# A change to a kernel

A Trainium2 kernel in raw Bass for eight cores. Each change is traced through the code before it is run; then its result is given, and at the end why.

## The inputs

From the reference program:

~~~python
kernel_name = 'mk_sandwich_d1_jaxref_2048_8c7254'
def setup_inputs(seed: int = 0):
    np.random.seed(seed)
    _w = jnp.asarray
    def _L0_attn_setup():
        import jax, jax.numpy as jnp
        import numpy as np
        HIDDEN = 2048
        HEADS = 16
        HEAD_DIM = HIDDEN // HEADS
        NEG = -10000000000.0
        key = jax.random.key(seed)
        k1, k2, k3 = jax.random.split(key, 3)
        x = jax.random.normal(k1, (2, 2048, HIDDEN), dtype=jnp.float32)
        w_qkv = jax.random.normal(k2, (HIDDEN, 3 * HIDDEN), dtype=jnp.float32) / np.sqrt(HIDDEN)
        w_out = jax.random.normal(k3, (HIDDEN, HIDDEN), dtype=jnp.float32) / np.sqrt(HIDDEN)
        return {'x': x, 'w_qkv': w_qkv, 'w_out': w_out}
    _L0_attn_in = _L0_attn_setup()
    def _L0_ffn_setup():
        import jax, jax.numpy as jnp
        import numpy as np
        NUM_EXPERTS = 8
        RANK = 16
        TOP_K = 2
        SCALING = 32.0 / RANK
        IN_F = 2048
        OUT_F = 2048
        key = jax.random.key(seed)
        k1, k2, k3, k4, k5 = jax.random.split(key, 5)
        B, T = (4, 2048)
        x = jax.random.normal(k1, (B, T, IN_F), dtype=jnp.float32)
        bound_w = 1.0 / np.sqrt(IN_F)
        weight = jax.random.uniform(k2, (OUT_F, IN_F), jnp.float32, -bound_w, bound_w)
        lora_A = jax.random.uniform(k3, (NUM_EXPERTS, RANK, IN_F), jnp.float32, -bound_w, bound_w)
        lora_B = 0.02 * jax.random.normal(k4, (NUM_EXPERTS, OUT_F, RANK), dtype=jnp.float32)
        router_w = jax.random.uniform(k5, (NUM_EXPERTS, IN_F), jnp.float32, -bound_w, bound_w)
        return {'x': x, 'weight': weight, 'lora_A': lora_A, 'lora_B': lora_B, 'router_w': router_w}
    _L0_ffn_in = _L0_ffn_setup()
    _d = {
        "L0_attn_x": _L0_attn_in["x"],
        "L0_attn_w_qkv": _L0_attn_in["w_qkv"],
        "L0_attn_w_out": _L0_attn_in["w_out"],
        "L0_ffn_weight": _L0_ffn_in["weight"],
        "L0_ffn_lora_A": _L0_ffn_in["lora_A"],
        "L0_ffn_lora_B": _L0_ffn_in["lora_B"],
        "L0_ffn_router_w": _L0_ffn_in["router_w"],
    }
    _x0 = _d["L0_attn_x"]
    _d["L0_attn_x"] = jax.random.normal(jax.random.fold_in(jax.random.key(seed), 1), (8, 2048, 2048), dtype=_x0.dtype)
    del _x0
    return _d
~~~

## The kernel

This version passes the check below. Parts that the changes do not touch are left out, as marked.

~~~python
import numpy as np
import ml_dtypes
import concourse.bass as bass
import concourse.mybir as mybir
from concourse.bass_utils import run_bass_kernel_spmd
from contextlib import ExitStack
F32 = mybir.dt.float32
BF16 = mybir.dt.bfloat16
U8 = mybir.dt.uint8
AF = mybir.ActivationFunctionType
ALU = mybir.AluOpType
S = 2048
D = 2048
H = 16
NT = 16
NCH = 16
NU = 32
EXP_BIAS = -20.0
EPS = 1e-5
QSCALE = float(1.0 / np.sqrt(128.0))
# ... lines 21 to 23 left out
KRING = 6
ATOMS = 24
QBLK = {0: 0, 4: 1}
KBLK = {1: 0, 5: 1}
# ... lines 28 to 30 left out
FIRST = [0]
for _u in range(NU):
    FIRST.append(FIRST[-1] + n_steps(_u))
NSLOT = FIRST[NU]
def slot_of(u, j):
    qb = u % 4
    per = 2 * qb + 2
    a, k = divmod(j, per)
    kinds = [("D0", 4 * qb), ("D1", 4 * qb + 2)]
    pairs = [("P", i) for i in range(0, 4 * qb, 2)]
    seq = pairs[:1] + kinds + pairs[1:]
    return a, seq[k][0], seq[k][1], k == 0, k == per - 1
def tiles_of(kind, i):
    if kind == "P":
        return ((i, 0, 0), (i + 1, 512, 0))
    if kind == "D0":
        return ((i, 0, 0), (i + 1, 512, 1))
    return ((i, 0, 2), (i + 1, 256, 3))
def closes(u, j, m, q):
    per = 2 * (u % 4) + 2
    for k in range(j, j - j % per + per):
        a, kind, i, first, last = slot_of(u, k)
        for n, (key, place, q0) in enumerate(tiles_of(kind, i)):
            for r in range(q0, 4):
# ... lines 55 to 68 stand in the diff
    while g >= FIRST[u + 1]:
        u += 1
    return u, g - FIRST[u]
def masks_before(g):
    n = 0
    for k in range(g):
        u, j = unit_step(k)
        if slot_of(u, j)[1] != "P":
            n += 1
    return n
# ... lines 79 to 86 stand in the diff
        self.mv = nc.alloc_semaphore(kind + "_mv")
        self.ln = nc.alloc_semaphore(kind + "_ln")
        self.rstd = nc.alloc_semaphore(kind + "_rstd")
        self.nmr = nc.alloc_semaphore(kind + "_nmr")
def build_program():
    nc = bass.Bass("TRN2", target_bir_lowering=False,
                   dynamic_dma_scratch_size=16384)
    x_in = nc.dram_tensor("x", [S, D], F32, kind="ExternalInput").ap()
    wqkv = nc.dram_tensor("wqkv", [8, NPIECE, 128, 2048], F32, kind="ExternalInput").ap()
    w_out = nc.dram_tensor("w_out", [D, D], F32, kind="ExternalInput").ap()
    weightT = nc.dram_tensor("weightT", [D, D], F32, kind="ExternalInput").ap()
    at_in = nc.dram_tensor("at", [128, NCH * 136], F32, kind="ExternalInput").ap()
    bflat_in = nc.dram_tensor("bflat", [128, D], F32, kind="ExternalInput").ap()
    x2_d = nc.dram_tensor("x2_d", [S, D], F32, kind="Internal").ap()
    out = nc.dram_tensor("out", [S, D], F32, kind="ExternalOutput").ap()
# ... lines 102 to 105 left out
        np.eye(128, dtype=ml_dtypes.bfloat16).view(np.uint8),
        np.triu(np.ones((128, 128))).astype(ml_dtypes.bfloat16).view(np.uint8),
        cvals.view(np.uint8)], axis=1)
# ... lines 109 to 117 stand in the diff
    ld_sat = sem("ld_sat")
    ld_sbf = sem("ld_sbf")
    ld_xr = [sem("ld_xr0"), sem("ld_xr1")]
# ... lines 121 to 125 left out
    L1, L2, L3, L4 = [LnSems(nc, k) for k in ("ln1", "ln2", "ln3", "ln4")]
    dve_xln = sem("dve_xln")
    act_xln = sem("act_xln")
    pe_xt = sem("pe_xt")
# ... lines 130 to 139 stand in the diff
    act_exp = sem("act_exp")
    dve_mask = sem("dve_mask")
    pe_av = sem("pe_av")
    dve_rcp = sem("dve_rcp")
    dve_att = sem("dve_att")
# ... lines 145 to 160 left out
    def at(name, shape, dtype, offset):
        return nc.alloc_sbuf_tensor_at(name, shape, dtype, offset=base + offset)
    XT = at("XT", [128, 32768], BF16, 0)
    AT = at("AT", [128, 32768], BF16, 65536)
    WR = at("WR", [128, 8 * 2048], BF16, 131072)
    KR = at("KR", [128, 2 * KRING * 512], BF16, 163840)
    VR = at("VR", [128, KRING * 4 * 258], BF16, 176128)
    QR = at("QR", [128, 2 * 2 * 512], BF16, 188512)
    EX = at("EX", [128, ERING * 1024], BF16, 192608)
    AS = at("AS", [128, 4 * 512], BF16, 202848)
# ... lines 171 to 173 left out
    srcp = at("srcp", [128, 8], F32, 212608)
# ... lines 175 to 177 left out
    sat = at("sat", [128, NCH * 136], BF16, 184320)
# ... lines 179 to 189 left out
    with ExitStack() as ph:
        P_s = ph.enter_context(nc.psum_tensor("P_s", [128, 2048], F32))
        P_O = ph.enter_context(nc.psum_tensor("P_O", [128, 1024], F32))
        P_j = ph.enter_context(nc.psum_tensor("P_j", [128, 1024], F32))
# ... lines 194 to 197 left out
    with ExitStack() as ph:
        P_f1 = ph.enter_context(nc.psum_tensor("P_f1", [128, 1024], F32))
        P_f2 = ph.enter_context(nc.psum_tensor("P_f2", [128, 1024], F32))
        P_x = ph.enter_context(nc.psum_tensor("P_x", [128, 512], F32))
        P_u = ph.enter_context(nc.psum_tensor("P_u", [128, 512], F32))
        P_f0 = ph.enter_context(nc.psum_tensor("P_f0", [128, 1024], F32))
    sid = cbuf[:, 0:256].bitcast(BF16)
    stri = cbuf[:, 256:512].bitcast(BF16)
    scon = cbuf[:, 512:544].bitcast(F32)
    EBIAS = scon[:, 0:1]
    EPSC = scon[:, 1:2]
    xT4 = XT[:].rearrange("p (q c f) -> p q c f", q=4, c=16)
# ... lines 210 to 232 left out
    def x_slot(t):
        k = t % 4 if 4 <= t < 8 else 4 + t % 4
        return xio[:, 2048 * k:2048 * k + 2048]
    def xln(t):
        if t < 12:
            return XT[:, 24576 + 2048 * (t % 4):24576 + 2048 * (t % 4) + 2048]
        return WR[:, 2048 * (6 + t % 2):2048 * (6 + t % 2) + 2048]
    def piece(p, k):
        s = (NPIECE * p + k) % WRING
        return WR[:, 2048 * s:2048 * s + 2048]
    def kt(u, a, i):
        r = (4 * (u // 4) + i // 4) % KRING
        o = (a * KRING + r) * 512 + 128 * (i % 4)
        return KR[:, o:o + 128]
    def vt(u, a, i):
        r = (4 * (u // 4) + i // 4) % KRING
        o = (r * 4 + i % 4) * 258 + 129 * a
        return VR[:, o:o + 129]
    def qt(u, a, o):
        c = ((u % 2) * 2 + a) * 512
        return QR[:, c + o:c + 512]
    def ex(g):
        return EX[:, 1024 * (g % ERING):1024 * (g % ERING) + 1024]
    def o_acc(k):
        o = 512 * (k // 2) + 129 * (k % 2)
        return P_O[:, o:o + 129]
    def o_view(first, inner):
        whole = P_O[:]
# ... lines 261 to 272 stand in the diff
        s.dma_start(out=cbuf[:], in_=consts_t.ap()).then_inc(ld_c, 16)
        def load_x(t):
            if t >= 8:
# ... lines 276 to 302 stand in the diff
                s.wait_ge(dve_att, n + 1)
                s.dma_start_transpose(out=aT4[:, 4 * (u % 4):4 * (u % 4) + 4, 2 * (u // 4) + a, :],
                                      in_=AS[:, 512 * (n % 4):512 * (n % 4) + 512]
                                      ).then_inc(ld_att[n % 4], 16)
        def load_xr(t):
            if t < 2:
                s.wait_ge(pe_av, NSLOT)
# ... lines 310 to 312 left out
            s.dma_start(out=xr[:, 2048 * (t % 2):2048 * (t % 2) + 2048],
                        in_=x_in[128 * t:128 * t + 128, :]).then_inc(ld_xr[t % 2], 16)
        load_xr(0)
        load_xr(1)
        for t in range(NT):
# ... lines 318 to 323 left out
            if t + 2 < NT:
# ... lines 325 to 331 left out
        s.wait_ge(act_xln2, NT)
        s.wait_ge(pe_o, 2 * NT)
        for t in range(3):
            load_x2(t)
        for t in range(NT - 1):
            s.wait_ge(dve_out, t + 1)
            s.dma_start(out=out[128 * t:128 * t + 128, :], in_=x2_slot(t)).then_inc(st_out[t % 4], 16)
            if t + 3 < NT:
                load_x2(t + 3)
        t = NT - 1
        for f in range(4):
            s.wait_ge(dve_out, NT + f)
# ... lines 344 to 348 left out
    def pool_program(g):
        def load_w(p, k):
            s = (NPIECE * p + k) % WRING
            g.dma_start(out=piece(p, k), in_=wqkv[p, k],
                        max_dma_last_dim=2048).then_inc(ld_w[s], 16)
        def load_wo(c, n, k):
            for i in range(n):
                g.dma_start(out=wo_chunk(c + i), in_=w_out[128 * (c + i):128 * (c + i) + 128, :],
                            max_dma_last_dim=2048).then_inc(ld_wo[k], 16)
        def load_wt(c, n, k):
# ... lines 359 to 371 stand in the diff
                    g.wait_ge(pe_pb, blk(4 * (p - 1) + 3, (0, 1, 3, 3)[k - 2]))
                load_w(p, k)
            if p == 1:
                g.dma_start(out=sbf[:], in_=bflat_in, max_dma_last_dim=2048).then_inc(ld_sbf, 16)
        g.wait_ge(pe_pb, blk(27, 5))
        load_wo(12, 2, 3)
        for q in range(3):
            g.wait_ge(pe_pb, blk(28 + q, 5))
            load_wo(4 * q, 4, q)
        g.wait_ge(pe_pb, blk(31, 5))
        load_wo(14, 2, 4)
        load_wt(0, 8, 0)
        g.wait_ge(pe_av, NSLOT)
        g.wait_ge(dve_att, 2 * NU)
        for k in range(4):
            g.wait_ge(ld_att[k], 16 * 16)
# ... lines 388 to 391 left out
    def vec_bn(v, L, n, srcs, k):
        for i, src in enumerate(srcs):
            ins = v.bn_stats(st(k, 6 * i, 6), src)
        ins.then_inc(L.bn, 1)
        v.wait_ge(L.bn, n + 1)
        v.bn_aggr(st(k, 24, 2), st(k, 0, 24)).then_inc(L.mv, 1)
    def vec_nmr(v, L, n, k):
        v.wait_ge(L.rstd, n + 1)
        v.tensor_scalar(st(k, 28), st(k, 24), st(k, 27), -1.0, ALU.mult, ALU.mult).then_inc(L.nmr, 1)
# ... lines 401 to 407 stand in the diff
        def tile_norm(t):
# ... lines 409 to 417 stand in the diff
        def tile_copy(t):
# ... lines 419 to 438 stand in the diff
        tile_copy(0)
        tile_norm(1)
        tile_stats(2)
        tile_copy(1)
        tile_norm(2)
        tile_stats(3)
        tile_copy(2)
        tile_norm(3)
        tile_copy(3)
        tile_stats(4)
        tile_norm(4)
        tile_stats(5)
        tile_norm(5)
        tile_copy(4)
        tile_stats(6)
# ... lines 454 to 522 stand in the diff
        att_copy(2 * NU - 1, NSLOT - 1)
        for t in range(NT):
            k = t % 2
# ... lines 526 to 530 left out
            for i in range(2):
                c = 2048 * k + 1024 * i
                ins = v.scalar_tensor_tensor(xr[:, c:c + 1024], hv[i], st(k, 27), xr[:, c:c + 1024],
                                             ALU.mult, ALU.add)
            ins.then_inc(dve_x2, 1)
# ... lines 536 to 538 left out
        def route(t):
# ... lines 540 to 544 left out
            v.tensor_scalar(snm[:, 0:1], stop8[:, 0:1], -1.0, None, ALU.mult).then_inc(dve_r, 1)
# ... lines 546 to 548 left out
            v.tensor_tensor(sw8[:], se8[:], ssel[:], ALU.mult).then_inc(dve_r, 1)
# ... lines 550 to 552 left out
            v.reciprocal(snm[:, 2:3], snm[:, 1:2]).then_inc(dve_r, 1)
            v.wait_ge(dve_r, 7 * t + 6)
            v.tensor_scalar(sw8[:], sw8[:], snm[:, 2:3], 2.0, ALU.mult, ALU.mult).then_inc(dve_r, 1)
# ... lines 556 to 559 left out
            wb = bass.AP(w.tensor, w.offset, [list(w.ap[0]), [1, 8], [0, 16]])
            v.tensor_tensor(su[:].rearrange("p (e r) -> p e r", r=16),
                            ax.rearrange("p (e r) -> p e r", r=16), wb, ALU.mult).then_inc(dve_u, 1)
# ... lines 563 to 568 left out
        def ff_stats(t, f):
            v.wait_ge(pe_q, 4 * t + f + 1)
            ins = v.bn_stats(st(t % 2, 6 * f, 6), ff_bank(t, f))
            if f == 3:
                ins.then_inc(L4.bn, 1)
                v.wait_ge(L4.bn, t + 1)
                v.bn_aggr(st(t % 2, 24, 2), st(t % 2, 0, 24)).then_inc(L4.mv, 1)
# ... lines 576 to 581 left out
        v.wait_ge(pe_av, NSLOT)
# ... lines 583 to 586 left out
        for t in range(NT):
# ... lines 588 to 590 left out
            if 1 <= t < NT - 1:
# ... lines 592 to 594 left out
            if 1 <= t < NT - 1:
                u_copy(t + 1)
            ff_stats(t, 3)
        t = NT - 1
        for f in range(4):
            v.wait_ge(act_x2s, f + 1)
            x2q = x2_slot(t)[:, 512 * f:512 * f + 512]
            v.scalar_tensor_tensor(x2q, ff_bank(t, f), st(t % 2, 27), x2q,
                                   ALU.mult, ALU.add).then_inc(dve_out, 1)
    def act_rstd(a, L, n, k):
        a.wait_ge(L.mv, n + 1)
        a.activation(st(k, 26), st(k, 25), AF.Ln, bias=EPSC, scale=1.0).then_inc(L.ln, 1)
        a.wait_ge(L.ln, n + 1)
        a.activation(st(k, 27), st(k, 26), AF.Exp, scale=-0.5).then_inc(L.rstd, 1)
# ... lines 609 to 620 stand in the diff
        def tile_copy(t):
            a.wait_ge(pe_xt, 2 * t + 2)
# ... lines 623 to 668 stand in the diff
            a.wait_ge(pe_s, g + 1)
            if g >= ERING:
# ... lines 671 to 689 stand in the diff
            a.wait_ge(ld_xr[k], 16 * (t // 2 + 1))
            a.activation(xr[:, 2048 * k:2048 * k + 2048], xr[:, 2048 * k:2048 * k + 2048], AF.Identity,
                         bias=st(k, 28), scale=1.0).then_inc(act_xs, 1)
            act_rstd(a, L3, t, 2 + k)
            if t >= 1:
                a.wait_ge(ld_x2T, 16 * t)
            a.activation(xln2[:], xr[:, 2048 * k:2048 * k + 2048], AF.Identity,
                         bias=st(2 + k, 28), scale=st(2 + k, 27)).then_inc(act_xln2, 1)
        def route(t):
            a.wait_ge(dve_r, 7 * t + 3)
            a.activation(se8[:], P_x[:, 0:8], AF.Exp, bias=snm[:, 0:1],
                         scale=1.0).then_inc(act_e8, 1)
        def ff_norm(t, f):
# ... lines 703 to 705 left out
            a.activation(sff[:, c:c + 512], ff_bank(t, f), AF.Identity, bias=st(t % 2, 28),
                         scale=st(t % 2, 27)).then_inc(act_ff, 1)
        route(0)
        route(1)
        for t in range(NT - 1):
            if 1 <= t:
                route(t + 1)
            act_rstd(a, L4, t, t % 2)
            for f in range(4):
                ff_norm(t, f)
        t = NT - 1
        act_rstd(a, L4, t, t % 2)
        a.wait_ge(ld_x2[t % 4], 16 * (t // 4 + 1))
        for f in range(4):
            x2q = x2_slot(t)[:, 512 * f:512 * f + 512]
# ... lines 721 to 729 stand in the diff
                if c == norm_cut(t) // 128:
                    pe.wait_ge(act_xln, t + 1)
                ins = pe.transpose(xTt[t % 2][:, 128 * c:128 * c + 128],
# ... lines 733 to 799 stand in the diff
                        pe.wait_ge(ld_w[w % WRING], 16 * (w // WRING + 1))
            if b in WPIECE:
                w = piece(p, WPIECE[b])
                for c in range(4 * q, 4 * q + 4):
                    ins = pe.matmul(bank, w[:, 128 * c:128 * c + 128], xT4[:, qb, c, :],
                                    start=(c == 0), stop=(c == 15))
            else:
                t = 2 * (b - 2) + q // 2
                for c in range(8 * (q % 2), 8 * (q % 2) + 8):
                    w = piece(p, 2 + c // 8)
                    ins = pe.matmul(bank[:, 256 * (q // 2):256 * (q // 2) + 256],
                                    xT4[:, qb, c, 128 * t:128 * t + 128],
                                    w[:, 256 * (c % 8):256 * (c % 8) + 256],
# ... lines 813 to 830 stand in the diff
                n = 512 - 128 * q0
                c = 1024 * (g % 2) + place
                ins = pe.matmul(P_s[:, c:c + n], kt(u, a, key), qt(u, a, 128 * q0),
                                start=True, stop=True)
            ins.then_inc(pe_s, 1)
        def values(u, j):
            g = FIRST[u] + j
            a, kind, i, first, last = slot_of(u, j)
            pe.wait_ge(act_exp, g + 1)
            if first and 2 * u + a >= 1:
                pe.wait_ge(dve_att, 2 * u + a)
            if kind != "P":
# ... lines 843 to 852 stand in the diff
                    c = place + 128 * (q - q0)
                    ins = pe.matmul(o_acc(q), e[:, c:c + 128], vt(u, a, key),
                                    start=(first and m == 0 and q % 2 == 0),
                                    stop=closes(u, j, m, q))
            ins.then_inc(pe_av, 1)
        def wait_att(qb):
            for n in (56 + 2 * qb, 57 + 2 * qb):
                pe.wait_ge(ld_att[n % 4], 16 * (n // 4 + 1))
        def out_half(t, h, c0, c1):
            acc = halves(t)[h]
            for c in range(c0, c1):
# ... lines 864 to 866 left out
                for f in range(2):
                    ins = pe.matmul(acc[:, 512 * f:512 * f + 512], aT4[:, t, c, :],
                                    wo_chunk(c)[:, 1024 * h + 512 * f:1024 * h + 512 * f + 512],
                                    start=(c == 0), stop=(c == 15))
            return ins
# ... lines 872 to 902 stand in the diff
                for k in range(ahead):
                    proj(u + 1, k)
                if g + 2 < NSLOT:
                    pe.wait_ge(act_exp, g + 1)
# ... lines 907 to 916 stand in the diff
                    if j == 0:
                        pe.wait_ge(dve_ev, blk(NU - 1, 5))
                        wait_att(0)
                    ins = out_half(0, 0, j, j + 1)
        ins.then_inc(pe_o, 1)
        values(NU - 1, n_steps(NU - 1) - 1)
        out_half(0, 1, 0, 16).then_inc(pe_o, 1)
        pe.wait_ge(dve_att, 2 * NU)
        for t in range(1, NT):
# ... lines 926 to 929 left out
            if t < NT - 1:
                for h in range(2):
                    out_half(t, h, 0, 16).then_inc(pe_o, 1)
            else:
                for c in range(NCH):
                    for h in range(2):
                        ins = out_half(t, h, c, c + 1)
                    if c == 3:
                        ins.then_inc(pe_wofree, 1)
                    elif c == 15:
                        ins.then_inc(pe_o, 2)
        def aux(t):
# ... lines 942 to 944 left out
            for c in range(NCH):
                ins = pe.matmul(P_x[:, 0:136], aT4[:, t, c, :], sat[:, 136 * c:136 * c + 136],
                                start=(c == 0), stop=(c == 15))
            ins.then_inc(pe_aux, 1)
# ... lines 949 to 954 left out
        def turn_u(t):
# ... lines 956 to 958 left out
            pe.transpose(P_u[:, 0:64].bitcast(BF16), su[:], sid).then_inc(pe_u, 1)
# ... lines 960 to 964 left out
        pe.wait_ge(dve_x2, NT - 1)
# ... lines 966 to 970 left out
        pe.wait_ge(dve_x2, NT)
# ... lines 972 to 986 left out
        for t in range(1, NT):
            for f in range(4):
# ... lines 989 to 993 left out
                if f == 0 and 1 <= t < NT - 1:
                    aux(t + 1)
                if f == 2 and 1 <= t < NT - 1:
# ... lines 997 to 1009 left out
def kernel(L0_attn_x, L0_attn_w_qkv, L0_attn_w_out, L0_ffn_weight,
# ... lines 1011 to 1025 left out
    at_a = np.concatenate([
        np.asarray(L0_ffn_router_w, np.float32).T,
        np.asarray(L0_ffn_lora_A, np.float32).reshape(128, D).T], axis=1)
    at_a = np.ascontiguousarray(at_a.reshape(16, 128, 136).transpose(1, 0, 2).reshape(128, 16 * 136))
    bflat_a = np.ascontiguousarray(
        np.asarray(L0_ffn_lora_B, np.float32).transpose(0, 2, 1).reshape(128, D))
# ... lines 1032 to 1041 left out
~~~

## The check

Each version is built for the chip and then run in the instruction-level simulator with its race detector on. The run must end, and the outputs must be finite and agree with the reference within bounds. A version can fail by a data race, a semaphore race, a deadlock, NaN or inf, wrong values, a read of memory that it has not written, or a refusal by the build. The simulator fills memory that was never written with NaN and refuses most reads of bytes that still belong to an earlier tile.

## Change 1, to the kernel above

~~~diff
--- before.py
+++ after.py
@@ -55,14 +55,49 @@
                 if r // 2 == q // 2 and (k, n, r) > (j, m, q):
                     return False
     return True
-LEAD = [("V", 0, 0), ("V", 0, 1), ("V", 0, 2), ("V", 0, 3), ("K", 0, 0), ("Q", 0, 0), ("K", 1, 0), ("Q", 1, 0)]
-LEAD_PIECE = {("Q", 0): 0, ("K", 0): 1, ("Q", 1): 4, ("K", 1): 5}
-NL = len(LEAD)
-PAIRS = [("V", 0, 0), ("K", 0, 0), ("Q", 0, 0), ("K", 1, 0), ("Q", 1, 0),
-         ("K", 0, 1), ("Q", 0, 1), ("V", 0, 1), ("K", 1, 1), ("Q", 1, 1)]
-NPB = len(PAIRS)
+NPT = 8
+CUT = (1024, 1024, 1024, 1024, 512, 512, 512, 512, 512, 512, 512, 512, 512, 512, 512, 512)
+GROUPS = [
+    (0, "V", 0, 0, 1, 0, "A"),
+    (0, "V", 0, 1, 1, 1, "A"),
+    (0, "V", 0, 2, 1, 2, "A"),
+    (0, "V", 0, 3, 1, 3, "A"),
+    (0, "K", 0, 0, 4, 0, "A"),
+    (0, "Q", 0, 0, 4, 1, "A"),
+    (0, "K", 1, 0, 4, 2, "A"),
+    (0, "Q", 1, 0, 4, 3, "A"),
+    (1, "V", 0, 0, 2, 0, "D"),
+    (1, "K", 0, 0, 2, 1, "D"),
+    (1, "Q", 0, 0, 2, 2, "D"),
+    (1, "K", 1, 0, 2, 3, "D"),
+    (1, "Q", 1, 0, 2, 0, "D"),
+    (1, "K", 0, 2, 2, 1, "D"),
+    (1, "Q", 0, 2, 2, 0, "D"),
+    (1, "V", 0, 2, 2, 1, "D"),
+    (1, "K", 1, 2, 2, 0, "D"),
+    (1, "Q", 1, 2, 2, 1, "D"),
+    (2, "V", 0, 0, 2, 0, "D"),
+    (2, "K", 0, 0, 2, 1, "D"),
+    (2, "Q", 0, 0, 2, 0, "D"),
+    (2, "K", 1, 0, 2, 1, "D"),
+    (2, "Q", 1, 0, 2, 0, "D"),
+    (2, "K", 0, 2, 2, 1, "D"),
+    (2, "Q", 0, 2, 2, 0, "D"),
+    (2, "V", 0, 2, 2, 1, "D"),
+    (2, "K", 1, 2, 2, 0, "D"),
+    (2, "Q", 1, 2, 2, 1, "D"),
+]
+PIECE = {("Q", 0): 0, ("K", 0): 1, ("Q", 1): 4, ("K", 1): 5}
+def evacuated(pick):
+    done = {"D": 0, "A": 0}
+    need = {"D": 0, "A": 0}
+    for i, g in enumerate(GROUPS):
+        done[g[6]] += 1
+        if pick(i, g):
+            need[g[6]] = done[g[6]]
+    return need
 def blk(u, b):
-    return 6 * (u - 2) + b + 1
+    return 6 * (u - 3) + b + 1
 WIDTH = {"P": 1024, "D0": 896, "D1": 384}
 def unit_step(g):
     u = 0
@@ -79,8 +114,6 @@
 def atoms_after(u, j):
     g = n_steps(u)
     return range(ATOMS * j // g, ATOMS * (j + 1) // g)
-def pairs_after(j):
-    return (5, 6) if j == 0 else (6 + j,)
 class LnSems:
     def __init__(self, nc, kind):
         self.bn = nc.alloc_semaphore(kind + "_bn")
@@ -109,9 +142,9 @@
     consts_t = nc.inline_tensor(np.ascontiguousarray(cpack), "consts")
     sem = nc.alloc_semaphore
     ld_c = sem("ld_c")
-    ld_x = [sem("ld_x%d" % k) for k in range(8)]
+    ld_x = [sem("ld_x%d" % k) for k in range(NT)]
     ld_w = [sem("ld_w%d" % k) for k in range(WRING)]
-    ld_xT = [sem("ld_xT0"), sem("ld_xT1")]
+    ld_xT = [sem("ld_xT%d" % k) for k in range(NT)]
     ld_att = [sem("ld_att%d" % k) for k in range(4)]
     ld_wo = [sem("ld_wo%d" % k) for k in range(5)]
     ld_wt = [sem("ld_wt%d" % k) for k in range(4)]
@@ -130,10 +163,9 @@
     dve_xt = sem("dve_xt")
     act_xt = sem("act_xt")
     dve_vones = sem("dve_vones")
-    pe_lead = sem("pe_lead")
-    act_lead = sem("act_lead")
-    pe_pair = sem("pe_pair")
-    dve_pair = sem("dve_pair")
+    pe_group = sem("pe_group")
+    act_group = sem("act_group")
+    dve_group = sem("dve_group")
     pe_pb = sem("pe_pb")
     dve_ev = sem("dve_ev")
     pe_s = sem("pe_s")
@@ -261,12 +293,41 @@
         return bass.AP(whole.tensor, whole.offset + first,
                        [list(whole.ap[0]), [512, 2], [129, 2]] + inner)
     def norm_cut(t):
-        return 1024 if t < 4 else 512
-    def lead_bank(l):
-        return (P_j, P_O)[l % 4 // 2][:, 512 * (l % 2):512 * (l % 2) + 512]
+        return CUT[t]
+    def group_bank(i):
+        k = GROUPS[i][5]
+        return (P_j, P_O)[k // 2][:, 512 * (k % 2):512 * (k % 2) + 512]
+    def group_copy(e, i):
+        u, what, h, t, n, _, _ = GROUPS[i]
+        bank = group_bank(i)
+        e.wait_ge(pe_group, i + 1)
+        if what == "V":
+            o = (4 * u + t) * 258
+            out = VR[:, o:o + 258 * n].rearrange("p (k f) -> p k f", f=129)[:, :, 0:128]
+            src = bank[:, 0:256 * n].rearrange("p (k f) -> p k f", f=128)
+        elif what == "K":
+            o = (h * KRING + u) * 512 + 128 * t
+            out = KR[:, o:o + 128 * n]
+            src = bank[:, 0:128 * n]
+        else:
+            out = qt(u, h, 128 * t)[:, 0:128 * n]
+            src = bank[:, 0:128 * n]
+        return out, src, QSCALE if what == "Q" else 1.0
     def ff_bank(t, f):
         n = (4 * t + f) % 6
         return (P_f0, P_f1, P_f2)[n // 2][:, 512 * (n % 2):512 * (n % 2) + 512]
+    def wait_group(e, pick):
+        need = evacuated(pick)
+        if need["D"]:
+            e.wait_ge(dve_group, need["D"])
+        if need["A"]:
+            e.wait_ge(act_group, need["A"])
+    def wait_turned(e, t):
+        if t < NPT:
+            e.wait_ge(dve_xt, t + 1)
+            e.wait_ge(act_xt, t + 1)
+        else:
+            e.wait_ge(ld_xT[t], 16)
     def st(k, i, n=1):
         return sst[:, 32 * k + i:32 * k + i + n]
     def sync_program(s):
@@ -276,27 +337,41 @@
                 f = t - 8 if t < 12 else t - 4
                 s.wait_ge(dve_xln, f + 1)
                 s.wait_ge(act_xln, f + 1)
-            s.dma_start(out=x_slot(t), in_=x_in[128 * t:128 * t + 128, :]).then_inc(ld_x[t % 8], 16)
+            s.dma_start(out=x_slot(t), in_=x_in[128 * t:128 * t + 128, :]).then_inc(ld_x[t], 16)
         def turn_x(t):
             s.wait_ge(dve_xln, t + 1)
             s.wait_ge(act_xln, t + 1)
             if t == 12:
-                s.wait_ge(ld_xT[0], 16 * 2)
-                s.wait_ge(ld_xT[1], 16 * 2)
+                for k in range(NPT, 12):
+                    s.wait_ge(ld_xT[k], 16)
             s.dma_start_transpose(out=xT4[:, t // 4, :, 128 * (t % 4):128 * (t % 4) + 128],
-                                  in_=xln(t)).then_inc(ld_xT[t % 2], 16)
-        for t in range(4):
-            load_x(t)
+                                  in_=xln(t)).then_inc(ld_xT[t], 16)
+        load_x(0)
+        load_x(1)
+        load_x(2)
+        load_x(3)
         s.wait_ge(ld_w[1], 16)
         load_x(4)
         load_x(5)
         s.wait_ge(ld_w[5], 16)
-        for t in range(6, 12):
-            load_x(t)
-        for t in range(8, NT):
-            turn_x(t)
-            if t + 4 < NT:
-                load_x(t + 4)
+        load_x(6)
+        load_x(7)
+        load_x(8)
+        load_x(9)
+        load_x(10)
+        load_x(11)
+        turn_x(8)
+        load_x(12)
+        turn_x(9)
+        load_x(13)
+        turn_x(10)
+        load_x(14)
+        turn_x(11)
+        load_x(15)
+        turn_x(12)
+        turn_x(13)
+        turn_x(14)
+        turn_x(15)
         for u in range(NU):
             for a in range(2):
                 n = 2 * u + a
@@ -359,13 +434,17 @@
             for i in range(n):
                 g.dma_start(out=wt_chunk(c + i), in_=weightT[128 * (c + i):128 * (c + i) + 128, :],
                             max_dma_last_dim=2048).then_inc(ld_wt[k], 16)
-        for k in (2, 3, 1, 0, 5, 4):
-            load_w(0, k)
+        load_w(0, 2)
+        load_w(0, 3)
+        load_w(0, 1)
+        load_w(0, 0)
+        load_w(0, 5)
+        load_w(0, 4)
         for p in range(1, 8):
             for k in range(NPIECE):
                 if p == 1 and k < 2:
-                    g.wait_ge(ld_xT[0], 16 * 4)
-                    g.wait_ge(ld_xT[1], 16 * 4)
+                    for t in range(max(NPT, 12), NT):
+                        g.wait_ge(ld_xT[t], 16)
                 elif k < 2:
                     g.wait_ge(pe_pb, blk(4 * (p - 2) + 3, k + 4))
                 else:
@@ -401,7 +480,7 @@
     def vector_program(v):
         v.memset(VR[:].rearrange("p (k f) -> p k f", f=129)[:, :, 128:129], 1.0).then_inc(dve_vones, 1)
         def tile_stats(t):
-            v.wait_ge(ld_x[t % 8], 16 * (t // 8 + 1))
+            v.wait_ge(ld_x[t], 16)
             if t >= 8:
                 v.wait_ge(act_xln, t - 7)
             vec_bn(v, L1, t, [x_slot(t)[:, 512 * i:512 * i + 512] for i in range(4)], t % 8)
@@ -409,9 +488,11 @@
             vec_nmr(v, L1, t, t % 8)
             v.wait_ge(L1.nmr, t + 1)
             if t >= 14:
-                v.wait_ge(ld_xT[t % 2], 16 * ((t - 8) // 2))
+                v.wait_ge(ld_xT[t - 2], 16)
+            elif 4 <= t < 12 and t - 4 < NPT:
+                v.wait_ge(pe_xt, 2 * (t - 3))
             elif 4 <= t < 12:
-                v.wait_ge(pe_xt, 2 * (t - 3))
+                v.wait_ge(ld_xT[t - 4], 16)
             n = norm_cut(t)
             v.tensor_scalar(xln(t)[:, 0:n], x_slot(t)[:, 0:n],
                             st(t % 8, 27), st(t % 8, 28), ALU.mult, ALU.add).then_inc(dve_xln, 1)
@@ -419,20 +500,47 @@
             v.wait_ge(pe_xt, 2 * t + 1)
             v.tensor_copy(xT4[:, t // 4, 0:8, 128 * (t % 4):128 * (t % 4) + 128],
                           xTt[t % 2][:, 0:1024].rearrange("p (c f) -> p c f", f=128)).then_inc(dve_xt, 1)
-        def pair_copy(i):
-            what, h, r = PAIRS[i]
-            bank = lead_bank(i) if i < 5 else P_j[:, 512 * (i % 2):512 * (i % 2) + 512]
-            v.wait_ge(pe_pair, i + 1)
-            if what == "V":
-                o = (4 + 2 * r) * 258
+        def evac(i):
+            out, src, scale = group_copy(v, i)
+            if GROUPS[i][1] == "Q":
+                v.tensor_scalar(out, src, scale, None, ALU.mult).then_inc(dve_group, 1)
+            else:
+                v.tensor_copy(out, src).then_inc(dve_group, 1)
+        def block_copy(u, b):
+            n = 6 * u + b
+            bank = P_j[:, 512 * (n % 2):512 * (n % 2) + 512]
+            v.wait_ge(pe_pb, blk(u, b))
+            if b in QBLK:
+                v.tensor_scalar(qt(u, QBLK[b], 0), bank, QSCALE, None, ALU.mult).then_inc(dve_ev, 1)
+            elif b in KBLK:
+                o = (KBLK[b] * KRING + u % KRING) * 512
+                v.tensor_copy(KR[:, o:o + 512], bank).then_inc(dve_ev, 1)
+            else:
+                o = ((u % KRING) * 4 + 2 * (b - 2)) * 258
                 v.tensor_copy(VR[:, o:o + 516].rearrange("p (k f) -> p k f", f=129)[:, :, 0:128],
-                              bank.rearrange("p (k f) -> p k f", f=128)).then_inc(dve_pair, 1)
-            elif what == "K":
-                o = (h * KRING + 1) * 512 + 256 * r
-                v.tensor_copy(KR[:, o:o + 256], bank[:, 0:256]).then_inc(dve_pair, 1)
-            else:
-                v.tensor_scalar(qt(1, h, 256 * r)[:, 0:256], bank[:, 0:256], QSCALE, None,
-                                ALU.mult).then_inc(dve_pair, 1)
+                              bank.rearrange("p (k f) -> p k f", f=128)).then_inc(dve_ev, 1)
+        def att_copy(n, g):
+            a = n % 2
+            r = srcp[:, 4 * a:4 * a + 4]
+            v.wait_ge(pe_av, g + 1)
+            v.reciprocal(r.rearrange("p (k f) -> p k f", f=2), o_view(128, [])).then_inc(dve_rcp, 1)
+            v.wait_ge(dve_rcp, n + 1)
+            if n >= 4:
+                v.wait_ge(ld_att[n % 4], 16 * (n // 4))
+            rb = bass.AP(r.tensor, r.offset, [list(r.ap[0]), [2, 2], [1, 2], [0, 128]])
+            v.tensor_tensor(AS[:, 512 * (n % 4):512 * (n % 4) + 512]
+                            .rearrange("p (k m f) -> p k m f", k=2, m=2),
+                            o_view(0, [[1, 128]]), rb, ALU.mult).then_inc(dve_att, 1)
+        def mask(u, j):
+            g = FIRST[u] + j
+            a, kind, i, first, last = slot_of(u, j)
+            e = ex(g)
+            two = e[:, 0:768]
+            diag = bass.AP(two.tensor, two.offset,
+                           [list(two.ap[0]), [tiles_of(kind, i)[1][1], 2], [1, 128]])
+            v.wait_ge(act_exp, g + 1)
+            v.tensor_tensor(diag, diag, stri[:].unsqueeze(1).broadcast_to([128, 2, 128]),
+                            ALU.mult).then_inc(dve_mask, 1)
         tile_stats(0)
         tile_norm(0)
         tile_stats(1)
@@ -454,69 +562,65 @@
         tile_copy(5)
         tile_norm(6)
         tile_stats(7)
-        pair_copy(0)
+        evac(8)
         tile_norm(7)
-        pair_copy(1)
+        evac(9)
         tile_copy(6)
         tile_stats(8)
-        pair_copy(2)
+        evac(10)
         tile_norm(8)
         tile_copy(7)
-        pair_copy(3)
+        evac(11)
         tile_stats(9)
-        pair_copy(4)
+        evac(12)
         tile_norm(9)
-        def block_copy(u, b):
-            n = 6 * u + b
-            bank = P_j[:, 512 * (n % 2):512 * (n % 2) + 512]
-            v.wait_ge(pe_pb, blk(u, b))
-            if b in QBLK:
-                v.tensor_scalar(qt(u, QBLK[b], 0), bank, QSCALE, None, ALU.mult).then_inc(dve_ev, 1)
-            elif b in KBLK:
-                o = (KBLK[b] * KRING + u % KRING) * 512
-                v.tensor_copy(KR[:, o:o + 512], bank).then_inc(dve_ev, 1)
-            else:
-                o = ((u % KRING) * 4 + 2 * (b - 2)) * 258
-                v.tensor_copy(VR[:, o:o + 516].rearrange("p (k f) -> p k f", f=129)[:, :, 0:128],
-                              bank.rearrange("p (k f) -> p k f", f=128)).then_inc(dve_ev, 1)
-            if u == 2 and 1 <= b < 5:
-                tile_norm(12 + b - 1)
-            if u == 2 and b < 4:
-                tile_stats(12 + b)
-        def att_copy(n, g):
-            a = n % 2
-            r = srcp[:, 4 * a:4 * a + 4]
-            v.wait_ge(pe_av, g + 1)
-            v.reciprocal(r.rearrange("p (k f) -> p k f", f=2), o_view(128, [])).then_inc(dve_rcp, 1)
-            v.wait_ge(dve_rcp, n + 1)
-            if n >= 4:
-                v.wait_ge(ld_att[n % 4], 16 * (n // 4))
-            rb = bass.AP(r.tensor, r.offset, [list(r.ap[0]), [2, 2], [1, 2], [0, 128]])
-            v.tensor_tensor(AS[:, 512 * (n % 4):512 * (n % 4) + 512]
-                            .rearrange("p (k m f) -> p k m f", k=2, m=2),
-                            o_view(0, [[1, 128]]), rb, ALU.mult).then_inc(dve_att, 1)
-        for u in range(NU):
+        mask(0, 0)
+        tile_stats(10)
+        evac(13)
+        mask(0, 1)
+        tile_norm(10)
+        evac(14)
+        att_copy(0, 1)
+        tile_stats(11)
+        mask(0, 2)
+        evac(15)
+        tile_norm(11)
+        mask(0, 3)
+        evac(16)
+        att_copy(1, 3)
+        evac(17)
+        tile_stats(12)
+        mask(1, 1)
+        evac(18)
+        tile_norm(12)
+        mask(1, 2)
+        evac(19)
+        tile_stats(13)
+        evac(20)
+        tile_norm(13)
+        att_copy(2, 7)
+        mask(1, 5)
+        evac(21)
+        tile_stats(14)
+        mask(1, 6)
+        evac(22)
+        tile_norm(14)
+        tile_stats(15)
+        evac(23)
+        evac(24)
+        tile_norm(15)
+        evac(25)
+        evac(26)
+        evac(27)
+        for u in range(2, NU):
             for j in range(n_steps(u)):
                 g = FIRST[u] + j
                 a, kind, i, first, last = slot_of(u, j)
                 if kind != "P":
-                    e = ex(g)
-                    two = e[:, 0:768]
-                    diag = bass.AP(two.tensor, two.offset,
-                                   [list(two.ap[0]), [tiles_of(kind, i)[1][1], 2], [1, 128]])
-                    v.wait_ge(act_exp, g + 1)
-                    v.tensor_tensor(diag, diag, stri[:].unsqueeze(1).broadcast_to([128, 2, 128]),
-                                    ALU.mult).then_inc(dve_mask, 1)
+                    mask(u, j)
                 if first and g >= 1:
                     att_copy(2 * u + a - 1, g - 1)
-                if u == 0:
-                    if j < 2:
-                        tile_stats(10 + j)
-                    for i in pairs_after(j):
-                        pair_copy(i)
-                    if 1 <= j < 3:
-                        tile_norm(9 + j)
-                elif u + 1 < NU:
+                if u + 1 < NU:
                     for k in atoms_after(u, j):
                         if k % 4 == 3:
                             block_copy(u + 1, k // 4)
@@ -609,12 +713,15 @@
         a.wait_ge(L.nmr, n + 1)
     def scalar_program(a):
         a.wait_ge(ld_c, 16)
+        a.activation(st(7, 31), EPSC, AF.Ln, bias=EPSC, scale=1.0)
         def tile_norm(t):
-            act_rstd(a, L1, t, t % 8)
+            a.wait_ge(L1.nmr, t + 1)
             if t >= 14:
-                a.wait_ge(ld_xT[t % 2], 16 * ((t - 8) // 2))
+                a.wait_ge(ld_xT[t - 2], 16)
+            elif 4 <= t < 12 and t - 4 < NPT:
+                a.wait_ge(pe_xt, 2 * (t - 3))
             elif 4 <= t < 12:
-                a.wait_ge(pe_xt, 2 * (t - 3))
+                a.wait_ge(ld_xT[t - 4], 16)
             n = norm_cut(t)
             a.activation(xln(t)[:, n:2048], x_slot(t)[:, n:2048], AF.Identity,
                          bias=st(t % 8, 28), scale=st(t % 8, 27)).then_inc(act_xln, 1)
@@ -623,46 +730,14 @@
             a.activation(xT4[:, t // 4, 8:16, 128 * (t % 4):128 * (t % 4) + 128],
                          xTt[t % 2][:, 1024:2048].rearrange("p (c f) -> p c f", f=128),
                          AF.Copy).then_inc(act_xt, 1)
-        def lead_copy(l):
-            what, h, t = LEAD[l]
-            a.wait_ge(pe_lead, l + 1)
-            bank = lead_bank(l)
-            if what == "V":
-                o = t * 258
-                a.activation(VR[:, o:o + 258].rearrange("p (k f) -> p k f", f=129)[:, :, 0:128],
-                             bank[:, 0:256].rearrange("p (k f) -> p k f", f=128),
-                             AF.Copy).then_inc(act_lead, 1)
-            elif what == "K":
-                o = h * KRING * 512
-                a.activation(KR[:, o:o + 512], bank, AF.Copy).then_inc(act_lead, 1)
-            else:
-                a.activation(qt(0, h, 0), bank, AF.Copy, scale=QSCALE).then_inc(act_lead, 1)
-        tile_norm(0)
-        tile_copy(0)
-        tile_norm(1)
-        tile_copy(1)
-        tile_norm(2)
-        lead_copy(0)
-        tile_copy(2)
-        tile_norm(3)
-        lead_copy(1)
-        tile_copy(3)
-        lead_copy(2)
-        tile_norm(4)
-        lead_copy(3)
-        lead_copy(4)
-        tile_norm(5)
-        lead_copy(5)
-        tile_copy(4)
-        lead_copy(6)
-        tile_copy(5)
-        tile_norm(6)
-        lead_copy(7)
-        tile_norm(7)
-        tile_copy(6)
-        tile_norm(8)
-        tile_copy(7)
-        tile_norm(9)
+        def root(t):
+            a.wait_ge(L1.mv, t + 1)
+            a.activation(st(t % 8, 26), st(t % 8, 25), AF.Ln, bias=EPSC, scale=1.0).then_inc(L1.ln, 1)
+            a.wait_ge(L1.ln, t + 1)
+            a.activation(st(t % 8, 27), st(t % 8, 26), AF.Exp, scale=-0.5).then_inc(L1.rstd, 1)
+        def evac(i):
+            out, src, scale = group_copy(a, i)
+            a.activation(out, src, AF.Copy, scale=scale).then_inc(act_group, 1)
         def exp(u, j):
             g = FIRST[u] + j
             w = WIDTH[slot_of(u, j)[1]]
@@ -671,19 +746,73 @@
                 a.wait_ge(pe_av, g - ERING + 1)
             a.activation(ex(g)[:, 0:w], P_s[:, 1024 * (g % 2):1024 * (g % 2) + w], AF.Exp,
                          bias=EBIAS, scale=1.0).then_inc(act_exp, 1)
+        root(0)
+        tile_norm(0)
+        tile_copy(0)
+        root(1)
+        tile_norm(1)
+        tile_copy(1)
+        root(2)
+        tile_norm(2)
+        evac(0)
+        tile_copy(2)
+        root(3)
+        tile_norm(3)
+        evac(1)
+        tile_copy(3)
+        evac(2)
+        evac(3)
+        root(4)
+        tile_norm(4)
+        evac(4)
+        root(5)
+        tile_norm(5)
+        evac(5)
+        tile_copy(4)
+        evac(6)
+        tile_copy(5)
+        root(6)
+        tile_norm(6)
+        evac(7)
+        root(7)
+        tile_norm(7)
+        tile_copy(6)
+        root(8)
+        tile_norm(8)
+        tile_copy(7)
         exp(0, 0)
         exp(0, 1)
-        for u in range(NU):
+        root(9)
+        tile_norm(9)
+        exp(0, 2)
+        root(10)
+        tile_norm(10)
+        exp(0, 3)
+        root(11)
+        tile_norm(11)
+        exp(1, 0)
+        exp(1, 1)
+        root(12)
+        exp(1, 2)
+        tile_norm(12)
+        exp(1, 3)
+        root(13)
+        exp(1, 4)
+        tile_norm(13)
+        exp(1, 5)
+        root(14)
+        exp(1, 6)
+        tile_norm(14)
+        exp(1, 7)
+        root(15)
+        exp(2, 0)
+        tile_norm(15)
+        exp(2, 1)
+        for u in range(2, NU):
             for j in range(n_steps(u)):
                 g = FIRST[u] + j + 2
                 if g < NSLOT:
                     exp(*unit_step(g))
-                if u == 0 and j < 2:
-                    tile_norm(10 + j)
-                if u == 1:
-                    for k in atoms_after(u, j):
-                        if k % 4 == 3 and k // 4 < 4:
-                            tile_norm(12 + k // 4)
         for t in range(NT):
             k = t % 2
             act_rstd(a, L2, t, k)
@@ -721,9 +850,11 @@
             a.activation(x2q, x2q, AF.Identity, bias=st(t % 2, 28), scale=1.0).then_inc(act_x2s, 1)
     def tensor_program(pe):
         pe.wait_ge(ld_c, 16)
-        def turn(t):
+        def turn(t, after_slot=None):
             pe.wait_ge(dve_xln, t + 1)
-            if t >= 2:
+            if after_slot is not None:
+                pe.wait_ge(act_exp, after_slot + 1)
+            elif t >= 2:
                 pe.wait_ge(dve_xt, t - 1)
                 pe.wait_ge(act_xt, t - 1)
             for c in range(NCH):
@@ -733,67 +864,42 @@
                                    xln(t)[:, 128 * c:128 * c + 128], sid)
                 if c % 8 == 7:
                     ins.then_inc(pe_xt, 1)
-        def lead(l):
-            what, h, t = LEAD[l]
-            bank = lead_bank(l)
-            if l >= 4:
-                pe.wait_ge(act_lead, l - 3)
-            n = t + 1 if what == "V" else 4
-            pe.wait_ge(dve_xt, n)
-            pe.wait_ge(act_xt, n)
+        def group(i):
+            u, what, h, t, n, k, _ = GROUPS[i]
+            bank = group_bank(i)
+            wait_group(pe, lambda j, g: j < i and g[5] == k)
+            for m in range(n):
+                wait_turned(pe, 4 * u + t + m)
             if what == "V":
-                for c in range(NCH):
-                    if c % 8 == 0:
-                        pe.wait_ge(ld_w[2 + c // 8], 16)
-                    ins = pe.matmul(bank[:, 0:256], xT4[:, 0, c, 128 * t:128 * t + 128],
-                                    piece(0, 2 + c // 8)[:, 256 * (c % 8):256 * (c % 8) + 256],
-                                    start=(c == 0), stop=(c == 15))
-            else:
-                k = LEAD_PIECE[(what, h)]
-                pe.wait_ge(ld_w[k], 16)
-                for c in range(NCH):
-                    ins = pe.matmul(bank, piece(0, k)[:, 128 * c:128 * c + 128], xT4[:, 0, c, :],
-                                    start=(c == 0), stop=(c == 15))
-            ins.then_inc(pe_lead, 1)
-        def pair(i):
-            what, h, r = PAIRS[i]
-            if i < 5:
-                bank = lead_bank(i)
-                pe.wait_ge(act_lead, min(i + 5, NL))
-                if i == 4:
-                    pe.wait_ge(dve_pair, 1)
-            else:
-                bank = P_j[:, 512 * (i % 2):512 * (i % 2) + 512]
-                pe.wait_ge(dve_pair, i - 1)
-            pe.wait_ge(dve_xt, 6 + 2 * r)
-            pe.wait_ge(act_xt, 6 + 2 * r)
-            if what == "V":
-                for m in range(2):
-                    t = 2 * r + m
+                for m in range(n):
                     for c in range(NCH):
-                        ins = pe.matmul(bank[:, 256 * m:256 * m + 256], xT4[:, 1, c, 128 * t:128 * t + 128],
+                        if c % 8 == 0:
+                            pe.wait_ge(ld_w[2 + c // 8], 16)
+                        ins = pe.matmul(bank[:, 256 * m:256 * m + 256],
+                                        xT4[:, u, c, 128 * (t + m):128 * (t + m) + 128],
                                         piece(0, 2 + c // 8)[:, 256 * (c % 8):256 * (c % 8) + 256],
                                         start=(c == 0), stop=(c == 15))
             else:
-                w = piece(0, LEAD_PIECE[(what, h)])
+                p = PIECE[(what, h)]
+                pe.wait_ge(ld_w[p], 16)
                 for c in range(NCH):
-                    ins = pe.matmul(bank[:, 0:256], w[:, 128 * c:128 * c + 128],
-                                    xT4[:, 1, c, 256 * r:256 * r + 256],
+                    ins = pe.matmul(bank[:, 0:128 * n], piece(0, p)[:, 128 * c:128 * c + 128],
+                                    xT4[:, u, c, 128 * t:128 * t + 128 * n],
                                     start=(c == 0), stop=(c == 15))
-            ins.then_inc(pe_pair, 1)
+            ins.then_inc(pe_group, 1)
         def proj(u, k):
             p, qb = divmod(u, 4)
             b, q = divmod(k, 4)
             n = 6 * u + b
             bank = P_j[:, 512 * (n % 2):512 * (n % 2) + 512]
             if q == 0:
-                if u == 2 and b < 2:
-                    pe.wait_ge(dve_pair, NPB)
+                if u == 3 and b < 2:
+                    wait_group(pe, lambda j, g: True)
                 else:
                     pe.wait_ge(dve_ev, blk(u, b) - 2)
-                if 2 <= u < 4 and b == 0:
-                    pe.wait_ge(ld_xT[0], 16 * 2 * (u - 1))
-                    pe.wait_ge(ld_xT[1], 16 * 2 * (u - 1))
+                if u == 3 and b == 0:
+                    for t in range(12, NT):
+                        wait_turned(pe, t)
                 if qb == 0:
                     for i in ((WPIECE[b],) if b in WPIECE else (2, 3)):
                         w = NPIECE * p + i
@@ -813,18 +919,17 @@
                                     start=(c == 0), stop=(c == 15))
             if q == 3:
                 ins.then_inc(pe_pb, 1)
-        def scores(u, j):
+        def scores(u, j, after_tile=None):
             g = FIRST[u] + j
             a, kind, i, first, last = slot_of(u, j)
             if first:
-                if u == 0:
-                    pe.wait_ge(act_lead, NL)
-                    pe.wait_ge(dve_xt, 8)
-                    pe.wait_ge(act_xt, 8)
-                elif u == 1:
-                    pe.wait_ge(dve_pair, 7 if a == 0 else 10)
+                if u < 3:
+                    wait_group(pe, lambda i, x: x[0] == u and x[2] == a and x[1] != "V")
                 else:
                     pe.wait_ge(dve_ev, blk(u, 1 if a == 0 else 5))
+            if after_tile is not None:
+                pe.wait_ge(dve_xt, after_tile + 1)
+                pe.wait_ge(act_xt, after_tile + 1)
             if g >= 2:
                 pe.wait_ge(act_exp, g - 1)
             for key, place, q0 in tiles_of(kind, i):
@@ -843,10 +948,12 @@
                 pe.wait_ge(dve_mask, masks_before(g + 1))
                 if u == 0:
                     pe.wait_ge(dve_vones, 1)
-                elif u == 1:
-                    pe.wait_ge(dve_pair, 8)
+                if u < 3:
+                    wait_group(pe, lambda i, x: x[0] == u and x[1] == "V")
                 else:
                     pe.wait_ge(dve_ev, blk(u, 3))
+            if g == 0:
+                wait_group(pe, lambda i, x: x[5] >= 2)
             e = ex(g)
             for m, (key, place, q0) in enumerate(tiles_of(kind, i)):
                 for q in range(q0, 4):
@@ -872,31 +979,79 @@
         def warm(n):
             for i in range(n):
                 pe.matmul(P_O[:, 896:1024], sid, stri, start=True, stop=True)
+        def warm(n):
+            for i in range(n):
+                pe.matmul(P_O[:, 896:1024], sid, stri, start=True, stop=True)
         warm(56)
         turn(0)
+        warm(4)
         turn(1)
-        lead(0)
+        warm(6)
+        group(0)
+        warm(4)
         turn(2)
-        lead(1)
+        group(1)
+        warm(4)
         turn(3)
-        lead(2)
-        lead(3)
-        lead(4)
-        lead(5)
+        warm(4)
+        group(2)
+        warm(4)
+        group(3)
+        warm(4)
+        group(4)
+        group(5)
         turn(4)
-        lead(6)
+        group(6)
         turn(5)
-        lead(7)
-        pair(0)
-        pair(1)
+        group(7)
+        group(8)
+        group(9)
         turn(6)
-        pair(2)
-        pair(3)
+        group(10)
+        group(11)
         turn(7)
-        pair(4)
-        scores(0, 0)
-        scores(0, 1)
-        for u in range(NU):
+        group(12)
+        scores(0, 0, after_tile=6)
+        scores(0, 1, after_tile=7)
+        group(13)
+        scores(0, 2)
+        values(0, 0)
+        group(14)
+        scores(0, 3)
+        values(0, 1)
+        group(15)
+        scores(1, 0)
+        values(0, 2)
+        group(16)
+        scores(1, 1)
+        values(0, 3)
+        group(17)
+        scores(1, 2)
+        values(1, 0)
+        group(18)
+        scores(1, 3)
+        values(1, 1)
+        group(19)
+        scores(1, 4)
+        values(1, 2)
+        group(20)
+        scores(1, 5)
+        values(1, 3)
+        group(21)
+        scores(1, 6)
+        values(1, 4)
+        group(22)
+        scores(1, 7)
+        values(1, 5)
+        group(23)
+        group(24)
+        scores(2, 0)
+        values(1, 6)
+        group(25)
+        group(26)
+        scores(2, 1)
+        group(27)
+        for u in range(2, NU):
             for j in range(n_steps(u)):
                 g = FIRST[u] + j
                 ahead = 1 if u >= 1 and u % 4 == 0 and j == 0 else 0
@@ -907,10 +1062,7 @@
                     scores(*unit_step(g + 2))
                 if g >= 1:
                     values(*unit_step(g - 1))
-                if u == 0:
-                    for i in pairs_after(j):
-                        pair(i)
-                elif u + 1 < NU:
+                if u + 1 < NU:
                     for k in atoms_after(u, j)[ahead:]:
                         proj(u + 1, k)
                 else:
~~~

### Trace

1. Hunks in diff order.
- Tables: LEAD and PAIRS become `GROUPS` (28 rows, banks k=0..3, evacuator A or D). `blk` now counts from unit 3.
- Semaphores: `ld_x` and `ld_xT` get one per tile; `pe_group`, `act_group`, `dve_group` replace lead and pair.
- Helpers: `group_bank`, `group_copy`, `wait_group`, `wait_turned`.
- Sync and Pool: loads unrolled, with new `ld_xT` waits.
- Vector: `evac`, `mask`, a hand-written order through units 0 and 1, loop from u=2.
- Scalar: an Ln into `st(7, 31)`, `root` split from `tile_norm`, a hand-written order.
- Tensor: `group`, `after_tile`, a repeated `def warm`, `warm(4)` and `warm(6)` between groups, a hand-written order.

2. Do the evacuation counts match issue order? ACT calls `evac(0)`..`evac(7)` ascending, and DVE calls `evac(8)`..`evac(27)` ascending. `evacuated` counts each engine's rows in that order. For group 10 (k=2), j<10 with k=2 gives rows 2 and 6, so act_group >= 7. Group 13 (k=1) picks row 9, so dve_group >= 2. The counts are right.

3. Slots. Steps are 4, 8 and 12, so FIRST is 0, 4, 12, 24. Unit 1's order is P, D0, D1, P, twice. The masks (1,1), (1,2), (1,5), (1,6) and the four of unit 0 are exactly the non-P slots. `att_copy(0,1)`, `(1,3)`, `(2,7)` fall on the heads' last slots, and the loop at u=2 issues `att_copy(3, 11)`. PE's loop begins with `scores(2,2)` and `values(1,7)`, continuing the written list without a gap or repeat.

4. Do the new scores overwrite transposes still being read? The waits pair slot 0 with tile 6 and slot 1 with tile 7. `scores(0, 0, after_tile=6)` waits for both xt counts to reach 7, and `scores(0,1,...)` for 8. The binding of `xTt` is left out; both last tiles are copied out before the slots that follow.

5. Can P_O values overwrite an unread group? `if g == 0: wait_group(pe, lambda i, x: x[5] >= 2)` needs act_group 8 and dve_group 4, covering rows 10 and 11. Later rows use k=0 and 1, in P_j. This closes.

6. Are xln, x slots and weights free? xln(12) and xln(13) use WR slots 6 and 7, while pieces 0..5 are in slots 0..5. Pool's slot 6 and 7 loads wait for ld_xT 12..15. xln(14) waits for ld_xT[12]. xln(8) waits for pe_xt 10, the end of tile 4's turn. `turn_x(12)` waits for ld_xT 8..11 before overwriting their XT source. x_slot(12) reloads tile 8's place after both xln counts reach 9. AT transposes follow `turn_x(15)` on SP, and that waits for all 16 norms. Closed.

7. QR: unit 2 uses unit 0's half. `evac(20)` waits for pe_group 21, and that group follows all of unit 0's scores on PE. The Trainium skill says matmuls complete in program order, so those reads are over.

8. Deadlock through the hand-written order? Start: PE runs groups 4 and 5 before turn(4), and they need only tiles 0..3 copied, evacs 0 and 1 and their weight pieces. DVE `evac(8)` precedes norm(7), but group 8 needs only copies of tiles 4 and 5 and evac 4. `root(9)` follows exp(0,1), whose scores need tile 7 copied; DVE copies it before norm(9).
Middle: `root(12)` follows exp(1,1). DVE reaches stats(12) after att_copy(1,3), which needs pe_av 4, hence scores(1,1) with act_exp 4; satisfied. DVE norm(12) needs evac(18), whose group needs ld_xT 8 and 9 and values(1,0), after scores(1,2), act_exp 5. ACT has already done exp(1,2) before tile_norm(12).
End: exp(1,7) uses scores after group 22. `scores(2,0)` needs evac(23) and evac(24), and DVE reaches them before norm(15). root(15) precedes exp(2,0), so norm(15) gets its rstd. exp(2,1) has pe_av >= 9, met by values(2,0)'s predecessors: pe_av 9 is slot 8, values(1,4). No cycle appears.

9. `proj` at u=3: b=0 and 1 wait for all groups; b=2 waits for dve_ev >= blk(3,2)-2 = 1. Bank parity agrees with the count. Pool's p=2, k=0 wait is blk(3,4), the last unit that uses old piece 4. Closed.

10. The early Ln writes `st(7, 31)`; tile columns in use are 0..28, so nothing reads it. `root` plus the nmr wait orders rstd before the norm reads it, because DVE makes nmr from rstd.

11. The warm calls. Each matmul is `pe.matmul(P_O[:, 896:1024], sid, stri, start=True, stop=True)`, in P_O's second bank (columns 512..1023). Which groups use that bank? k=3: rows 3, 7 and 11. Row 3 writes P_O columns 512..767. The second `def warm` repeats the first and alters nothing.

12. Calls before group(3), including the one after group(2), have no live group in the k=3 bank; group(2) is in P_O[:, 0:512], another bank. They close.

13. The call after it: `group(3)`, `warm(4)`, `group(4)`. Group 3's last matmul does `ins.then_inc(pe_group, 1)`, giving 4. ACT's `evac(3)` waits `pe_group` >= 4 and reads P_O[:, 512:768]. `warm` has no wait. So four PE writes into that bank are unordered with ACT's read of it.

14. Are they really simultaneous? ACT's earlier work (tile_copy(3), evac(2)) depends on work before group 3, whose 16 matmuls of 256 columns take over 1.7 µs. ACT is probably waiting when pe_group reaches 4. The four warm matmuls follow at once, about 55 to 107 ns each, while an activation takes 186 ns plus 0.83 ns per element. Overlap is very likely.

15. Do disjoint columns save it? The Trainium skill's PSUM page says that two engines on one bank and quadrant collide even at disjoint columns, TensorE write against ScalarE read included. Both accesses cover all 128 partitions. `start=True` clears bits but not data, so values alone would survive; the order is what is missing. Group 7's wait for evac(3) comes later than warm.

16. Forecast: the new order, counts and buffers hold. The fault met first is the bank conflict between `warm(4)` after `group(3)` and ACT's `evac(3)` in P_O's second bank. Some doubt remains whether the detector works by bank or by byte. The forecast is a data race.

Verdict before the run: it fails with a data race (chance of passing: 30 in 100).

### Result

The version failed with a data race.

~~~text
PsumBankConflict: PSUM bank conflict (core 0): Activation READ(P_O) and the earlier PE WRITE(P_O) both use PSUM bank 5, partitions 0-31, and nothing orders them: the earlier instruction is PE instruction #214 and engine Activation is only synchronized with PE instructions through #210.
Prior Instruction I-4435 :  PE Matmult out=[dt.float32@P_O_set+896:[[1024, 128], [1, 128]]] in=[dt.bfloat16@cbuf_52_set+128:[[272, 128], [1, 128]], dt.bfloat16@cbuf_52_set:[[272, 128], [1, 128]]] start_tensor_calc=True stop_tensor_calc=True tile_size=(128, 128) tile_position=(0, 0) 
Current Instruction I-2724 : ACT Activation out=[dt.bfloat16@VR_47_set+774:[[6192, 128], [129, 2], [1, 128]]] in=[dt.float32@P_O_set+512:[[1024, 128], [1, 256]], 0, 1, 0] func=ActivationFunctionType.Copy  update:S[act_group]++1
~~~

## Trying a fix

Step 13 found it. PE #210 is the last matmul of `group(3)`; #214 ends the following `warm(4)`, at P_O+896. The Activation read at P_O+512 into VR+774 is `evac(3)`, in the same bank 5. The burst needs a bank whose reader PE has waited for.

~~~diff
--- before.py
+++ after.py
@@ -998,5 +998,7 @@
         warm(4)
         group(3)
-        warm(4)
+        pe.wait_ge(act_group, 1)
+        for i in range(4):
+            pe.matmul(P_j[:, 384:512], sid, stri, start=True, stop=True)
         group(4)
         group(5)
~~~

The four matmuls now write the first bank of P_j. Its only earlier reader is `evac(0)`, which `act_group` >= 1 covers, and `group(4)` makes the same wait next and overwrites the bank from `start=True`. Every other warm call precedes `group(3)`, when nothing reads bank 5. No count changes and no deadlock is added. The risk is a second fault in the hand-written order, hidden until now. Chance of passing: 87 in 100.

The patched version passed the check.

The run confirms that the order found missing was the fault that stopped the version; the patched version was not run on a chip. The patch cures it: only the four filler matmuls gain a wait for `evac(0)`, which `group(4)` needs anyway, and no real group gives up an overlap. That `evac(0)` is the only earlier reader of the first bank of P_j rests also on the left-out binding of `xTt`.

## Why change 1 failed

The deciding rule comes from the message and the Trainium skill's page on PSUM: two engines on one bank and quadrant need an order, even at disjoint columns. Before the change the only printed warm call, `warm(56)`, preceded every group, so PE order covered its writes.

A chip would be harmed too if the accesses meet. The page gives `PSUM_COLLISION`, status 1004 and mostly wrong data for the reader. How often they meet was not run.

The trace in hindsight. The forecast before the first run was right, by the right cause. Steps 11 and 13 decided it: the bank, and the writes that nothing orders.

Step 15 is false in "so values alone would survive". Clearing bits leaves the data, but that page says a colliding read mostly returns wrong data, 65 to 83 % of a whole-bank read started together and less for smaller footprints such as this one.

Step 16's doubt "by bank or by byte" is settled: by bank, since columns 512 to 767 and 896 to 1023 are disjoint.

Step 4 rests on the left-out binding of `xTt`. Step 14's overlap is an estimate, not run. The patched version passed, so the run showed no second fault behind the first.

To carry over. When PE filler matmuls are placed between accumulation groups, check by PSUM bank and quadrant, not by column, whether a group whose copy is still pending on another engine shares the filler's bank and quadrant. The group's completion count does not cover PE writes issued after it.
